# A change to a kernel

A Trainium2 kernel in raw Bass. Each change is traced through the code before it is run; then its result is given, and at the end why.

## The inputs

From the reference program:

~~~python
kernel_name = 'mk_xattn_ffn_d2_seqx_r4_af35d9'
~~~

The reference program's inputs, by name, type and shape:

~~~text
x: float32 [1, 2048, 256]
ctx_1024: float32 [1, 1601, 256]
mask_Bx1x1xS2_ff1: float32 [1, 1, 1, 1601]
mask_BxS2_bf0: bool [1, 1601]
L0_xattn_wq: float32 [256, 256]
L0_xattn_bq: float32 [256]
L0_xattn_wk: float32 [256, 256]
L0_xattn_bk: float32 [256]
L0_xattn_wv: float32 [256, 256]
L0_xattn_bv: float32 [256]
L0_xattn_wo: float32 [256, 256]
L0_xattn_bo: float32 [256]
L0_ffn_g_shared: float32 [256]
L0_ffn_W1_s: float32 [2, 256, 1024]
L0_ffn_b1_s: float32 [2, 1024]
L0_ffn_W2_s: float32 [2, 1024, 256]
L0_ffn_b2_s: float32 [2, 256]
L0_ffn_g_routed: float32 [256]
L0_ffn_W1_r: float32 [8, 256, 1024]
L0_ffn_b1_r: float32 [8, 1024]
L0_ffn_W2_r: float32 [8, 1024, 256]
L0_ffn_b2_r: float32 [8, 256]
L0_ffn_centroids: float32 [256, 8]
L1_xattn_Wq: float32 [256, 256]
L1_xattn_bq: float32 [256]
L1_xattn_Wk: float32 [256, 256]
L1_xattn_bk: float32 [256]
L1_xattn_Wv: float32 [256, 256]
L1_xattn_bv: float32 [256]
L1_xattn_Wo: float32 [256, 256]
L1_xattn_bo: float32 [256]
L1_ffn_theta: float32 [256, 256]
L1_ffn_phi: float32 [256, 256]
L1_ffn_theta_noise: float32 [256, 256]
L1_ffn_phi_noise: float32 [256, 256]
~~~

## The kernel

This version passes the check below. Parts that the changes do not touch are left out, as marked.

~~~python
import concourse.bass as bass
from concourse import mybir
from contextlib import ExitStack
F32 = mybir.dt.float32
BF16 = mybir.dt.bfloat16
F16 = mybir.dt.float16
F32R = mybir.dt.float32r
U8 = mybir.dt.uint8
ALU = mybir.AluOpType
ACT = mybir.ActivationFunctionType
AX = mybir.AxisListType
P = 128
# ... lines 13 to 22 left out
NC = S // CH
TPC = CH // P
GROUP = 32
QH = P // GROUP
NQ = H // QH
UNITS = NC * NQ
PARTS = 2
PRODUCTS = ((0, 0), (0, 1), (1, 0))
HALF = P // 2
BLOCK_HEADS = P // HD
E_S, E_R = 2, 8
NE = E_S + E_R
HID = 1024
HT = HID // P
KCH = [(n, min(CH, KV - n)) for n in range(0, KV, CH)]
BCH = [(n, CH) for n in range(0, KV - CH, CH)] + [(KV - 66, 66)]
K_STACK = [0, 0, 1]
Q_STACK = [0, 1, 0]
SHIFT_ROW = HD * len(K_STACK)
MASK_ROW = SHIFT_ROW + PARTS
STACK = MASK_ROW + PARTS
WSCALE = 64.0
SAFE_SCORE = 68.0
LAMBDA = 3.0
PIECE = DH * HID // 2
HPIECE = PIECE // 2
EARLY = 2
PRE_LOADS = 16 * 6
AHEAD = 2
KEYS_AHEAD = 2
HB = 4
V_FIRST = (0, 9)
V_MORE = (0, 11)
V_LATE = 2
CUTS = NE * 4 * 2
CUTS_OF = [0] + [7] * (NQ - 1) + [5] * (UNITS - NQ - 1) + [4]
FIRST_CUT = [sum(CUTS_OF[:u]) for u in range(UNITS + 1)]
assert FIRST_CUT[-1] == CUTS
C_RING = 3
T = 128
COPIED = (1, 2, 3, 5, 6, 7)
MAX_STEPS = 2 * S // T + E_R - 1
SLOTS = (MAX_STEPS + 3) * T
FILLS = 14
WARM = 24
LN_EPS = 1e-5
RMS_EPS = float(2.0 ** -23)
ROUND = 1.5 * 2.0 ** 23
PAIRS = 2 * KT
S_RING = 3
# ... lines 73 to 78 stand in the diff
    pass
def m_of(t):
    return KLAST if t == KT - 1 else P
def side_pieces(layer):
    order = []
    for c in range(NC + 1):
        done, ahead = c >= 1, c + 1 < NC
        turns = [("turn", c + 1, 0), ("turn", c + 1, 1)] if ahead else []
        outs = [("out", c - 1, 0), ("out", c - 1, 1)] if done else []
        asked = [("query", c + 1, 0), ("query", c + 1, 1)] if ahead else []
        back = [("xturn", c - 1, 0), ("xturn", c - 1, 1)] if done else []
        if layer == 0:
            order += outs + turns + asked[:1] + back + asked[1:] + ([("logit", c - 1, 0)] if done else [])
        else:
            order += turns + outs if c >= 1 else outs + turns
            order += asked + back + ([("wave", c - 1, i) for i in range(TPC)] if done else [])
    return {name: n for n, name in enumerate(order)}
def attention(nc, g, layer):
    w = g.attn[layer]
    first = layer == 0
    at = side_pieces(layer)
    with ExitStack() as es:
        sb = lambda name, shape, dt: es.enter_context(nc.sbuf_tensor(f"{name}_{layer}", shape, dt))
        sem = lambda name: nc.alloc_semaphore(name=f"{name}_{layer}")
        kst = sb("kst", [P, H // 2, KV + 1], F32)
        v = sb("v", [P, KT, NQ, QH, GROUP], F32)
        prob = sb("prob", [P, P_RING, QH, CH], F32)
        late_base = nc.sbuf_base
        late = sb("late", [P, 14 * CH], F32)
        xn = sb("xn", [P, TPC, D], F32)
        xpT = sb("xpT", [P, PARTS, DH, CH], F16)
        qparts = sb("qparts", [P, DH, PARTS, CH], F32R)
        scratch_base = nc.sbuf_base
        scratch = sb("scratch", [P, CH], F32)
        amat = nc.alloc_sbuf_tensor_at(f"amat_{layer}", [P, DH, P], F32R, offset=scratch_base)
        maskparts = nc.alloc_sbuf_tensor_at(f"maskparts_{layer}", [KT, PARTS, P], F32R, offset=scratch_base + DH * P * 4)
        wqp = sb("wqp", [P, PARTS, DH, D], F16)
        wo = sb("wo", [P, DH, D], F32)
        bo = sb("bo", [P, D], F32)
        bvp = sb("bvp", [P, DH], F32)
        bqk = g.bqk[layer]
        stats = sb("stats", [P, TPC, 6], F32)
        mv = sb("mv", [P, TPC, 2], F32)
        rstd = sb("rstd", [P, TPC], F32)
        ostats = sb("ostats", [P, TPC, 6], F32)
        omv = sb("omv", [P, TPC, 2], F32)
        ovar, orstd, orms, opow, oscale, ogrow, oshift = (
            sb(n, [P, TPC], F32) for n in ("ovar", "orstd", "orms", "opow", "oscale", "ogrow", "oshift"))
# ... lines 127 to 163 left out
        on = late[:, 4 * CH:6 * CH].rearrange("p (i d) -> p i d", d=D)
# ... lines 165 to 170 left out
            zeros = late[:, 10 * CH:11 * CH]
        else:
            power = late[:, 6 * CH:14 * CH].rearrange("p (t d) -> p t d", d=D)
            back0 = qparts[:].bitcast(F32).rearrange("p o r (n d) -> p (o r n) d", d=D)
            back = g.ctxT[:].rearrange("p h k -> p (h k)")[:, 0:GATHERS * D].rearrange("p (n d) -> p n d", d=D)
        banks = g.banks
        score = [banks[:, 2 * i:2 * i + 2, :] for i in range(S_RING)]
        outp = [banks[:, 2 * S_RING + i, :] for i in range(2)]
        turn = [score[0][:, 0, :], score[0][:, 1, :]]
        pj = [score[1][:, 0, :], score[1][:, 1, :], score[2][:, 0, :]]
        nrm = score[2][:, 1, :]
        slow_score = [banks[:, 4 * i:4 * i + 4, :].rearrange("p b s -> p (b s)") for i in range(2)]
        tailbank = [score[0][:, 0, :], score[0][:, 1, :], score[1][:, 0, :], score[1][:, 1, :]]
        x_loaded = [sem(f"x_loaded{c}") for c in range(NC)]
        wq_loaded, wk_loaded, wv_loaded, wo_loaded = (sem(n) for n in ("wq_loaded", "wk_loaded", "wv_loaded", "wo_loaded"))
        ctx_loaded = [sem(f"ctx_loaded{n}") for n in range(len(KCH))]
        mask_loaded, zero_ready = sem("mask_loaded"), sem("zero_ready")
        prepared, sel_ready, v_cleared, mask_step, maskt_ready, heads_ready = (
            sem(n) for n in ("prepared", "sel_ready", "v_cleared", "mask_step", "maskt_ready", "heads_ready"))
        mask_stored, shift_stored, b_loaded, q_stored = (sem(n) for n in ("mask_stored", "shift_stored", "b_loaded", "q_stored"))
        shifts_loaded, m_shifted = sem("shifts_loaded"), sem("m_shifted")
        k_loaded = [sem(f"k_loaded{q}") for q in range(NQ)]
        q_loaded = [sem(f"q_loaded{b}") for b in range(Q_RING)]
        turned, untangled, projected, high_ready, k_split = (
            sem(n) for n in ("turned", "untangled", "projected", "high_ready", "k_split"))
        brow_ready, a_done, a_ready, product_ready, normed, sized = (
            sem(n) for n in ("brow_ready", "a_done", "a_ready", "product_ready", "normed", "sized"))
        widest_ready, flag_step, v_projected, v_ready = (
            sem(n) for n in ("widest_ready", "flag_step", "v_projected", "v_ready"))
        stat_step, var_ready, rstd_ready, xn_ready, q_split = (
            sem(n) for n in ("stat_step", "var_ready", "rstd_ready", "xn_ready", "q_split"))
        scores_done, exp_done, pv_done = sem("scores_done"), sem("exp_done"), sem("pv_done")
        bv_loaded, bo_loaded = sem("bv_loaded"), sem("bo_loaded")
        out_read, chain_step, hpk_done = sem("out_read"), sem("chain_step"), sem("hpk_done")
        side_done, side_free = sem("side_done"), sem("side_free")
        bo_added, ostat_step, ovar_ready, pool_step, orstd_ready, oscale_step = (
            sem(n) for n in ("bo_added", "ostat_step", "ovar_ready", "pool_step", "orstd_ready", "oscale_step"))
        on_ready, evac_step = sem("on_ready"), sem("evac_step")
        wq_high, wq_split, bias_ready, turn_high, m_high = (
            sem(n) for n in ("wq_high", "wq_split", "bias_ready", "turn_high", "m_high"))
        if first:
            early_hidden, early_gelu, early_split = (sem(n) for n in ("early_hidden", "early_gelu", "early_split"))
            rows_step, rows_ready, rows_stored, xhl_stored = (
                sem(n) for n in ("rows_step", "rows_ready", "rows_stored", "xhl_stored"))
            gain_loaded, gain_ready, high_done, piece_done, cent_step, logit_step = (
                sem(n) for n in ("gain_loaded", "gain_ready", "high_done", "piece_done", "cent_step", "logit_step"))
            gate_ready = sem("gate_ready")
            piece_loaded = [sem(f"piece_loaded{i}") for i in range(C_RING)]
            piece_stored = [sem(f"piece_stored{i}") for i in range(C_RING)]
            filled = sem("filled")
        else:
            gathered = [sem(f"gathered{c}") for c in range(NC)]
            added, power_ready, rooted, final_done, out_stored = (
                sem(n) for n in ("added", "power_ready", "rooted", "final_done", "out_stored"))
            tail_step, tail_high, squared = (sem(n) for n in ("tail_step", "tail_high", "squared"))
        m_added, m_stat, m_var, m_rstd, m_xn, m_turned, m_copied, m_query, m_split, m_qstored = (
            sem(f"m_{n}") for n in ("added", "stat", "var", "rstd", "xn", "turned", "copied", "query", "split", "qstored"))
        m_gathered, m_mask, m_loaded, m_scored, m_topped, m_part, m_parts, m_stored, m_weight, m_step, m_kstored, m_qloaded = (
            sem(f"m_{n}") for n in ("gathered", "mask", "loaded", "scored", "topped", "part", "parts", "stored", "weight", "step", "kstored", "qloaded"))
        block = es.enter_context(nc.Block())
        keys = [("k", o, n) for o in range(DH) for n in range(len(KCH))]
        bounds = [("y", o, n) for o in range(DH) for n in range(len(BCH))]
        queries = [("q", o, 0) for o in range(DH)]
        jobs = keys + queries + bounds
        job = {name: n for n, name in enumerate(jobs)}
        done_before = 0 if first else KEYS_AHEAD
        highs = [j for j in jobs if j[0] != "y"]
        high = {name: n for n, name in enumerate(highs)}
        NCT = DH * len(KCH) if first else 0
        def safe_is_off(eng):
            eng.wait_ge(flag_step, 3)
            return eng.If(eng.value_load(g.safe[:], min_val=0, max_val=1) == 0)
        def lanes_of(a, s):
            return slice(HALF * a + s, HALF * a + SHIFT_ROW, len(K_STACK))
        def stack_rows(dram, part, quad, k0, k1):
            o, half = quad // 2, quad % 2
            rows = dram[part, o * P:(o + 1) * P, k0:k1]
            return rows.rearrange("(r t i a) k -> t a r i k", r=HD, t=2, a=2)[half]
        def unit_of(name, c, i):
            return {"out": NQ * (c + 1) + i, "turn": NQ * (c - 1) + (first or c == 1), "query": NQ * (c - 1) + 1 + i + first,
                    "xturn": NQ * (c + 1) + 2,
                    "logit": NQ * (c + 1) + 3, "wave": NQ * (c + 1) + 2 + min(i, 1)}[name]
        def side_bank(name, c, i):
            u = unit_of(name, c, i)
            return outp[(u + 1) % 2] if u < UNITS else tailbank[at[name, c, i] % len(tailbank)]
        def packed(c, i):
            return scratch[:] if i == 0 and c % 2 else hpk[:, i, :]
        def loads_of(u):
            b, n = u % Q_RING, u // Q_RING
            return Q_FIRST[b] + Q_LOADS * n if b < NQ else Q_LOADS * (n + 1)
        def sides_before(u):
            return sum(unit_of(*name) < u for name in at)
        def piece_of(k):
            e = (E_R, E_R + 1, *range(E_R))[k // 8]
            return e, k // 2 % 4, k % 2
        def stored_by(i, k):
            return 16 * len(range(i, k, C_RING))
        def beside(b):
            return v[:].rearrange("p t (i b) j n -> p t b i j n", b=2)[:, :, b, :, :, HD * (1 - b):HD * (2 - b)]
        def operands(c):
            return g.xhl[:, c] if c == NC - 1 else xhl
        def load_keys(eng, quad, groups):
            for s in groups:
# ... lines 274 to 282 left out
        def gather(pool, into, c, n, signal):
            t, k = c * TPC + n // 2, n % 2
            pool.indirect_dma_start(out=into[:, n, :], out_offset=None, in_=g.result_dram,
                                    in_offset=bass.IndirectOffsetOnAxis(ap=g.slot[:, k, t:t + 1], axis=0)).then_inc(signal, 16)
        @block.sync
        def _(sp):
# ... lines 289 to 347 left out
            def load_first_shifts(signal):
                for a in range(2):
                    for u in range(NQ):
                        rows = g.shift_dram[:, u * QH:(u + 1) * QH, 0:CH].rearrange("p (i a) k -> a p i k", a=2)
                        sp.dma_start(qst[HALF * a + SHIFT_ROW:HALF * a + STACK, u, :, :], rows[a]).then_inc(signal, 16)
# ... lines 353 to 488 left out
            if first:
                store_operands(NC - 1)
                sp.wait_ge(rows_stored, 16 * NC)
                sp.wait_ge(g.w0_loaded, 16)
            else:
                for c in range(NC - 1):
                    sp.wait_ge(final_done, c + 1)
                    sp.dma_start(g.out[c * CH:(c + 1) * CH, :].rearrange("(t p) d -> p t d", p=P),
                                 g.x[:, c * TPC:(c + 1) * TPC, :]).then_inc(out_stored, 16)
                for i in range(TPC):
                    t = (NC - 1) * TPC + i
                    sp.wait_ge(final_done, NC + i)
                    sp.dma_start(g.out[t * P:(t + 1) * P, :], g.x[:, t, :]).then_inc(out_stored, 16)
                sp.wait_ge(out_stored, 16 * (NC - 1 + TPC))
        @block.gpsimd
        def _(pool):
            def clear_values():
                for b in range(2):
                    nc.gpsimd.memset(beside(b), 1.0).then_inc(v_cleared, 1)
            def load_projection():
                pool.dma_start(bo[:], w.bo.rearrange("(a n) -> a n", a=1).broadcast_to([P, D])).then_inc(bo_loaded, 16)
                for b in range(2):
                    for j in range(QH):
                        pool.dma_start(wo[GROUP * j + HD * b:GROUP * j + HD * (b + 1), :, :],
                                     w.wo.rearrange("(i b j r) n -> b j r i n", i=DH, b=2, j=QH)[b, j]).then_inc(wo_loaded, 16)
                with nc.allow_non_contiguous_dma("a bias per row of values"):
                    for b in range(2):
                        for j in range(QH):
                            pool.dma_start(bvp[GROUP * j + HD * b:GROUP * j + HD * (b + 1), :],
                                           w.bv.rearrange("(i b j r) -> b j r i", i=DH, b=2, j=QH)[b, j]).then_inc(bv_loaded, 16)
            if first:
                nc.gpsimd.memset(g.ident[:], 0.0).then_inc(prepared, 1)
                pool.wait_ge(prepared, 1)
                nc.gpsimd.affine_select(out=g.ident[:], in_=g.ident[:], compare_op=ALU.not_equal, fill=1.0,
                                        base=0, pattern=[[-1, P]], channel_multiplier=1).then_inc(prepared, 1)
                nc.gpsimd.memset(g.expo[:], -0.5).then_inc(sel_ready, 1)
                nc.gpsimd.memset(g.lane[:], 1.0).then_inc(sel_ready, 1)
                pool.wait_ge(sel_ready, 2)
                nc.gpsimd.affine_select(out=g.lane[:], in_=g.lane[:], compare_op=ALU.is_ge, fill=0.0, base=0,
                                        pattern=[[-GROUP, QH]], channel_multiplier=1).then_inc(sel_ready, 1)
                pool.wait_ge(sel_ready, 3)
                nc.gpsimd.affine_select(out=g.lane[:], in_=g.lane[:], compare_op=ALU.is_ge, fill=0.0, base=HD - 1,
                                        pattern=[[GROUP, QH]], channel_multiplier=-1).then_inc(sel_ready, 1)
            nc.gpsimd.memset(maskt[:] if first else masku8[:], 1.0 if first else 0).then_inc(maskt_ready, 1)
            if first:
                clear_values()
            if not first:
                for n in range(GATHERS):
                    if n == 2:
# ... lines 538 to 543 stand in the diff
            def add_bias(c):
                pool.wait_ge(xn_ready, TPC * (c + 1))
                nc.gpsimd.tensor_tensor(g.x[:, c * TPC:(c + 1) * TPC, :], g.x[:, c * TPC:(c + 1) * TPC, :],
                                        bo[:].unsqueeze(1).broadcast_to([P, TPC, D]), ALU.add).then_inc(bo_added, 1)
            def scales(c):
                n = 6 * c
                pool.wait_ge(ovar_ready, c + 1)
                if not first:
                    nc.gpsimd.tensor_tensor(orstd[:], ovar[:], g.expo[:], ALU.pow).then_inc(orstd_ready, 1)
                    return
                nc.gpsimd.tensor_tensor(orstd[:], ovar[:], g.expo[:], ALU.pow).then_inc(pool_step, 1)
                pool.wait_ge(pool_step, n + 1)
                nc.gpsimd.tensor_tensor(opow[:], omv[:, :, 1], orstd[:], ALU.mult).then_inc(pool_step, 1)
                pool.wait_ge(pool_step, n + 2)
                nc.gpsimd.tensor_tensor(opow[:], opow[:], orstd[:], ALU.mult).then_inc(pool_step, 1)
                pool.wait_ge(pool_step, n + 3)
                nc.gpsimd.tensor_scalar(opow[:], opow[:], RMS_EPS, None, ALU.add).then_inc(pool_step, 1)
                pool.wait_ge(pool_step, n + 4)
                nc.gpsimd.tensor_tensor(oscale[:], opow[:], g.expo[:], ALU.pow).then_inc(pool_step, 1)
                pool.wait_ge(pool_step, n + 5)
                nc.gpsimd.tensor_tensor(orms[:], opow[:], oscale[:], ALU.mult).then_inc(pool_step, 1)
                pool.wait_ge(pool_step, n + 6)
                nc.gpsimd.tensor_tensor(oscale[:], oscale[:], orstd[:], ALU.mult).then_inc(orstd_ready, 1)
            def fill_slots():
                for quad in range(NQ):
                    pool.wait_ge(k_loaded[quad], 16 * K_LOADS)
                nc.gpsimd.memset(zeros, 0.0).then_inc(filled, 1)
                pool.wait_ge(filled, 1)
                for n in range(FILLS):
                    pool.wait_ge(pv_done, KT + 3 * n)
                    r0, per = n * (SLOTS // FILLS), SLOTS // FILLS // P
                    pool.dma_start(g.slot_dram[r0:r0 + per * P, :].rearrange("(p r) n -> p r n", p=P),
                                   zeros.bitcast(F16)[:, 0:2 * D].unsqueeze(1).broadcast_to([P, per, 2 * D])).then_inc(g.slots_filled, 16)
                sure = 2 * S
                pool.dma_start(g.result_dram[sure:MAX_STEPS * T, :].rearrange("(p r) n -> p r n", p=P),
                               zeros[:, 0:D].unsqueeze(1).broadcast_to([P, (MAX_STEPS * T - sure) // P, D])).then_inc(g.slots_filled, 16)
            def split_rows(c):
                pool.wait_ge(on_ready, TPC * (c + 1))
                if c >= 1:
                    pool.wait_ge(rows_stored, 16 * c)
                nc.gpsimd.tensor_copy(xrows[:, :, 0, :], on).then_inc(rows_step, 1)
                pool.wait_ge(rows_step, c + 1)
                nc.gpsimd.tensor_tensor(xrows[:, :, 1, :], on, xrows[:, :, 0, :], ALU.subtract).then_inc(rows_ready, 1)
            if first:
                pool.wait_ge(mask_loaded, 32)
                nc.gpsimd.tensor_scalar(maskt[:], maskt[:], 4e9 * WSCALE, -4e9 * WSCALE, ALU.mult, ALU.add).then_inc(mask_step, 1)
            root_of_variance(0, var_ready, rstd_ready)
            if first:
                for c in range(1, NC):
                    pool.dma_start(g.x[:, c * TPC:(c + 1) * TPC, :],
                                   g.x_in[c * CH:(c + 1) * CH, :].rearrange("(t p) d -> p t d", p=P)).then_inc(x_loaded[c], 16)
            load_projection()
            pool.wait_ge(sized, 6)
            nc.gpsimd.partition_all_reduce(widest[:], sizes[:], P, bass.bass_isa.ReduceOp.max).then_inc(widest_ready, 1)
            with safe_is_off(pool):
                for c in range(1, NC):
                    if not first:
                        pool.wait_ge(v_ready, KT)
                        if c >= 2:
                            pool.wait_ge(m_added, GATHERS * (c - 1))
                        for n in range(GATHERS):
                            gather(pool, back, c, n, m_gathered)
                    pool.wait_ge(m_var, c)
                    nc.gpsimd.tensor_tensor(rstd[:], mv[:, :, 1], g.expo[:], ALU.pow).then_inc(m_rstd, 1)
                if not first:
                    pool.wait_ge(m_added, GATHERS * (NC - 1))
# ... lines 610 to 616 stand in the diff
                if c + 1 < NC:
                    root_of_variance(c + 1, var_ready, rstd_ready)
                    add_bias(c + 1)
                if first and c == 0:
                    fill_slots()
# ... lines 622 to 628 stand in the diff
                        split_rows(c - 1)
            scales(NC - 1)
            if first:
                split_rows(NC - 1)
                pool.wait_ge(g.slots_filled, 16 * (FILLS + 1))
            else:
                for c in range(NC):
                    pool.wait_ge(gathered[c], 16 * GATHERS)
        @block.scalar
        def _(act):
            if first:
                for n in range(KV // CH):
                    act.dma_start(ctx[:, n * TPC:(n + 1) * TPC, :],
                                  g.ctx[n * CH:(n + 1) * CH, :].rearrange("(t p) d -> p t d", p=P)).then_inc(ctx_loaded[n], 16)
                act.dma_start(ctx[0:KLAST, KT - 1, :], g.ctx[(KT - 1) * P:KV, :]).then_inc(ctx_loaded[KV // CH], 16)
            def scale_bias():
                loaded(wq_loaded, 32)
                nc.scalar.activation(bqrow[:, 1, :], bqrow[:, 0, :], ACT.Copy, scale=1.0 / LAMBDA).then_inc(brow_ready, 1)
            def untangle_context(n):
                act.wait_ge(turned, n + 1)
                n0, wd = KCH[n // DH]
                nc.scalar.activation(g.ctxT[:, n % DH, n0:n0 + wd], turn[n % 2][:, 0:wd], ACT.Copy).then_inc(untangled, 1)
            def high_weights():
                loaded(wq_loaded, 32)
                nc.scalar.activation(wqp[:, 0], wq, ACT.Copy, scale=WSCALE).then_inc(wq_high, 1)
            def untangle_queries():
                for h in range(DH):
                    act.wait_ge(turned, NCT + h + 1)
                    nc.scalar.activation(xpT[:, 0, h, :], turn[h], ACT.Copy).then_inc(turn_high, 1)
            def high_part(kind, o, n):
                if job[kind, o, n] >= done_before:
                    act.wait_ge(projected, job[kind, o, n] + 1 - done_before)
                if kind == "k":
                    n0, wd = KCH[n]
                    dst, bias = kparts[:, o, 0, n0:n0 + wd], bqk[:, 1, o:o + 1]
                else:
                    act.wait_ge(bias_ready, 1)
                    wd = CH
                    dst, bias = qparts[:, o, 0, :], bqk[:, 0, o:o + 1]
                nc.scalar.activation(dst, pj[job[kind, o, n] % 3][:, 0:wd], ACT.Identity, bias=bias).then_inc(high_ready, 1)
            def loaded(signal, count):
                act.wait_ge(signal if first else g.pre_loaded, count if first else PRE_LOADS)
            def values(t):
                m = m_of(t)
                act.wait_ge(v_projected, t + 1)
                for b in range(2):
                    src = outp[t % 2][0:m, 0:D].rearrange("p (i b j r) -> p b i j r", i=2, b=2, j=QH)[:, b]
                    dst = v[0:m, t, :, :, :].rearrange("p (i b) j n -> p b i j n", b=2)[:, b, :, :, HD * b:HD * (b + 1)]
                    ins = nc.scalar.activation(dst, src, ACT.Copy)
                    if b:
                        ins.then_inc(v_ready, 1)
            loaded(b_loaded, 32)
            for n in range(len(KCH)):
                if first:
                    untangle_context(DH * n)
                    untangle_context(DH * n + 1)
                if n:
                    high_part("k", 0, n - 1)
# ... lines 687 to 707 left out
            for t in range(V_MORE[layer], KT):
                if t == KT - V_LATE:
                    nc.scalar.activation(warm[0:1, 0:1], bqk[0:1, 0, 0:1], ACT.Exp, scale=0.0)
                values(t)
            act.wait_ge(v_ready, KT)
            for u in range(UNITS):
                for n in range(PAIRS):
                    G, t, m = u * PAIRS + n, u * KT + n // 2, m_of(n // 2)
                    act.wait_ge(scores_done, G + 1)
                    if n % 2 == 0 and t >= P_RING:
                        act.wait_ge(pv_done, t - P_RING + 1)
                    nc.scalar.activation(prob[0:m, t % P_RING, 2 * (n % 2):2 * (n % 2) + 2, :],
                                         score[G % S_RING][0:m, :, :], ACT.Exp, scale=0.25 / WSCALE).then_inc(exp_done, 1)
            if first:
                act.wait_ge(g.b1_loaded, 16)
                nc.scalar.activation(g.b1[0:1, 1, 0:1], g.b1[0:1, 0, 0:1], ACT.Gelu)
                for k in range(EARLY * HT):
                    act.wait_ge(early_hidden, k + 1)
                    if k >= HB:
                        act.wait_ge(early_split, k - HB + 1)
                    for dst in (g.hid[:, k % HB, :], g.hh[:, k // HT, k % HT, :]):
                        nc.scalar.activation(dst, banks[:, HB + k % HB, :], ACT.Gelu, bias=g.b1[:, 0, k % HT:k % HT + 1],
                                             scale=1.0 / WSCALE).then_inc(early_gelu, 1)
            if not first:
                def root(a, b):
                    act.wait_ge(power_ready, b)
                    nc.scalar.activation(power[:, a:b, :], power[:, a:b, :], ACT.Sqrt, scale=1.0 / WSCALE ** 2).then_inc(rooted, 1)
                c = NC - 1
                for n in range(c):
                    root(n * TPC, (n + 1) * TPC)
                for h in range(DH):
                    act.wait_ge(side_done, at["xturn", c, h] + 1)
                    nc.scalar.activation(xpT[:, 0, h, :], side_bank("xturn", c, h), ACT.Copy).then_inc(tail_high, 1)
                for i in range(TPC):
                    act.wait_ge(side_done, at["wave", c, i] + 1)
                    if i >= 2:
                        act.wait_ge(power_ready, c * TPC + i - 1)
                    nc.scalar.activation(square[i % 2], side_bank("wave", c, i), ACT.Square).then_inc(squared, 1)
                    if i:
                        root(c * TPC + i - 1, c * TPC + i)
                root(NT - 1, NT)
        @block.vector
        def _(dve):
            def statistics(c, source, sums, moments, step, n):
                for i in range(TPC):
                    nc.vector.bn_stats(sums[:, i, :], source[:, c * TPC + i, :]).then_inc(step, 1)
                for i in range(TPC):
                    dve.wait_ge(step, n + i + 1)
                    nc.vector.bn_aggr(moments[:, i, :], sums[:, i, :]).then_inc(step, 1)
                dve.wait_ge(step, n + 2 * TPC)
            def combine(c, source, signal, sums, base):
                dve.wait_ge(signal, 16 * GATHERS * (1 if signal is not m_gathered else c))
                for n in range(GATHERS):
                    t, k = c * TPC + n // 2, n % 2
                    if k:
                        dve.wait_ge(sums, base + n)
                    nc.vector.scalar_tensor_tensor(g.x[:, t, :], source[:, n, :], g.weight[:, k, t:t + 1], g.x[:, t, :],
                                                   ALU.mult, ALU.add).then_inc(sums, 1)
                dve.wait_ge(sums, base + GATHERS)
            def query_statistics(c):
                if first:
                    dve.wait_ge(x_loaded[c], 16)
                else:
                    combine(c, back0 if c == 0 else back, gathered[c], added, GATHERS * c)
                statistics(c, g.x, stats, mv, stat_step, 2 * TPC * c)
                nc.vector.tensor_scalar_add(mv[:, :, 1], mv[:, :, 1], LN_EPS).then_inc(var_ready, 1)
            def normalise(c):
                dve.wait_ge(rstd_ready, c + 1)
                for i in range(TPC):
                    nc.vector.tensor_scalar(xn[:, i, :], g.x[:, c * TPC + i, :], mv[:, i, 0:1], rstd[:, i:i + 1],
                                            ALU.subtract, ALU.mult).then_inc(xn_ready, 1)
            def split_weights():
                dve.wait_ge(b_loaded if first else g.pre_loaded, 32 if first else PRE_LOADS)
                nc.vector.tensor_scalar_mul(bqk[:, 0, :], bqk[:, 0, :], WSCALE).then_inc(bias_ready, 1)
                dve.wait_ge(wq_high, 1)
                nc.vector.scalar_tensor_tensor(wqp[:, 1], wq, WSCALE, wqp[:, 0], ALU.mult, ALU.subtract).then_inc(wq_split, 1)
            def low_turned():
                for h in range(DH):
                    dve.wait_ge(turn_high, h + 1)
                    nc.vector.tensor_tensor(xpT[:, 1, h, :], turn[h], xpT[:, 0, h, :], ALU.subtract).then_inc(untangled, 1)
            def low_part(kind, o, n):
                dve.wait_ge(high_ready, high[kind, o, n] + 1)
                if kind == "k":
                    n0, wd = KCH[n]
                    top_, low_, bias = (kparts[:, o, 0, n0:n0 + wd].bitcast(F32), kparts[:, o, 1, n0:n0 + wd], bqk[:, 1, o:o + 1])
                else:
                    wd = CH
                    top_, low_, bias = qparts[:, o, 0, :].bitcast(F32), qparts[:, o, 1, :], bqk[:, 0, o:o + 1]
                nc.vector.scalar_tensor_tensor(low_, pj[job[kind, o, n] % 3][:, 0:wd], bias, top_,
                                               ALU.add, ALU.subtract).then_inc(k_split if kind == "k" else q_split, 1)
            def bound_product(o, n):
                n0, wd = BCH[n]
                i = o * len(BCH) + n
                dve.wait_ge(projected, job["y", o, n] + 1 - done_before)
                if i >= 2:
                    dve.wait_ge(normed, i - 1)
                nc.vector.tensor_tensor(product[:, i % 2, 0:wd], pj[job["y", o, n] % 3][:, 0:wd], kparts[:, o, 0, n0:n0 + wd].bitcast(F32),
                                        ALU.mult).then_inc(product_ready, 1)
            def largest(o):
                dve.wait_ge(normed, len(BCH) * (o + 1))
                nc.vector.reduce_max(sizes[0:3 * GROUP, o:o + 1], nrm[0:3 * GROUP, 0:CH], AX.X).then_inc(sized, 1)
                nc.vector.reduce_max(sizes[3 * GROUP:P, o:o + 1], nrm[3 * GROUP:P, 0:BCH[-1][1]], AX.X).then_inc(sized, 1)
            nc.vector.memset(zrow, 1.0).then_inc(zero_ready, 1)
            dve.wait_ge(zero_ready, 1)
            nc.vector.memset(zrow[0:PARTS * H, :], 0.0).then_inc(zero_ready, 1)
            nc.vector.memset(sizes[:], 0.0).then_inc(sized, 1)
            dve.wait_ge(sized, 1)
            if not first:
                for b in range(2):
                    nc.vector.memset(beside(b), 1.0).then_inc(v_cleared, 1)
            if first:
                dve.wait_ge(prepared, 2)
                own = g.ownhead[:].rearrange("p (r j) -> p r j", j=BLOCK_HEADS)
                nc.vector.reduce_sum(own[:, 0, :], g.ident[:].rearrange("p (r j) -> p j r", j=BLOCK_HEADS), AX.X).then_inc(heads_ready, 1)
                dve.wait_ge(heads_ready, 1)
# ... lines 823 to 829 left out
                query_statistics(0)
            def mask_parts():
                dve.wait_ge(mask_step, 1)
                nc.vector.tensor_copy(maskparts[:, 0, :], maskt[:]).then_inc(mask_step, 1)
                dve.wait_ge(mask_step, 2)
                nc.vector.tensor_tensor(maskparts[:, 1, :], maskt[:], maskparts[:, 0, :].bitcast(F32), ALU.subtract).then_inc(mask_step, 1)
                dve.wait_ge(mask_step, 3)
                nc.vector.scalar_tensor_tensor(maskt[:], maskt[:], -1.0, maskt[:], ALU.mult, ALU.max).then_inc(mask_step, 1)
                dve.wait_ge(mask_step, 4)
                nc.vector.reduce_max(sizes[0:KT, 2:3], maskt[:], AX.X).then_inc(sized, 1)
            def bound_matrix():
                if first:
                    dve.wait_ge(heads_ready, 3)
                dve.wait_ge(a_done, 1)
                nc.vector.tensor_tensor(amat[:], nrm[:, 0:D].rearrange("p (o n) -> p o n", o=DH),
                                        g.ownhead[:].unsqueeze(1).broadcast_to([P, DH, P]), ALU.mult).then_inc(a_ready, 1)
            mask_parts()
            if first:
                normalise(0)
            for n in range(len(KCH)):
                low_part("k", 0, n)
            split_weights()
            if first:
                low_turned()
            for n in range(len(KCH)):
                low_part("k", 1, n)
            if not first:
                bound_matrix()
                query_statistics(0)
            else:
                bound_matrix()
            if not first:
                normalise(0)
                low_turned()
            for name in queries:
                low_part(*name)
            for _, o, n in bounds:
                bound_product(o, n)
                if n == len(BCH) - 1:
                    largest(o)
            dve.wait_ge(widest_ready, 1)
            nc.vector.tensor_scalar(flags[:, 0:2], widest[0:1, 0:2], 16.0 * SAFE_SCORE ** 2 / (D + LAMBDA ** 2), None, ALU.is_le).then_inc(flag_step, 1)
            nc.vector.tensor_scalar(flags[:, 2:3], widest[0:1, 2:3], 0.0, None, ALU.is_le).then_inc(flag_step, 1)
            dve.wait_ge(flag_step, 2)
            nc.vector.tensor_reduce(g.safe[:], flags[:, 0:3], AX.X, ALU.min).then_inc(flag_step, 1)
            with safe_is_off(dve):
                nc.vector.memset(g.marker[:], 0.0).then_inc(m_split, DH)
                for c in range(1, NC):
                    if first:
                        dve.wait_ge(x_loaded[c], 16)
                    else:
                        combine(c, back, m_gathered, m_added, GATHERS * (c - 1))
                    statistics(c, g.x, stats, mv, m_stat, 2 * TPC * (c - 1))
                    nc.vector.tensor_scalar_add(mv[:, :, 1], mv[:, :, 1], LN_EPS).then_inc(m_var, 1)
                    dve.wait_ge(m_rstd, c)
                    for i in range(TPC):
                        nc.vector.tensor_scalar(xn[:, i, :], g.x[:, c * TPC + i, :], mv[:, i, 0:1], rstd[:, i:i + 1],
                                                ALU.subtract, ALU.mult).then_inc(m_xn, 1)
                    for h in range(DH):
                        n = DH * (c - 1) + h + 1
                        dve.wait_ge(m_turned, n)
                        nc.vector.tensor_copy(xpT[:, 0, h, :], banks[:, h, :]).then_inc(m_high, 1)
                        dve.wait_ge(m_high, n)
                        nc.vector.tensor_tensor(xpT[:, 1, h, :], banks[:, h, :], xpT[:, 0, h, :], ALU.subtract).then_inc(m_copied, 1)
                    dve.wait_ge(q_stored, 16 * DH)
                    if c >= 2:
                        dve.wait_ge(m_qstored, 16 * DH * (c - 1))
                    for o in range(DH):
                        n = DH * (c - 1) + o + 1
                        dve.wait_ge(m_query, n)
                        nc.vector.tensor_scalar(qparts[:, o, 0, :], banks[:, DH + o, :], bqk[:, 0, o:o + 1], None, ALU.add).then_inc(m_step, 1)
                        dve.wait_ge(m_step, n)
                        nc.vector.scalar_tensor_tensor(qparts[:, o, 1, :], banks[:, DH + o, :], bqk[:, 0, o:o + 1],
                                                       qparts[:, o, 0, :].bitcast(F32), ALU.add, ALU.subtract).then_inc(m_split, 1)
                if not first:
                    nc.vector.memset(g.weight[:, :, TPC:NT], 0.0).then_inc(m_weight, 1)
                    dve.wait_ge(m_weight, 1)
                nc.vector.memset(g.marker[:], 0.0).then_inc(m_topped, 2)
                dve.wait_ge(m_topped, 2)
                with dve.Fori(0, H) as h:
                    for t in range(NT):
                        dve.wait_ge(m_scored, h * NT + (t + 1))
                        nc.vector.reduce_max(top[:, 0, t:t + 1], slow_score[t % 2][:, 0:KV], AX.X).then_inc(m_topped, 1)
                    dve.wait_ge(m_topped, h * NT + (NT + 2))
                    nc.vector.tensor_scalar_mul(top[:, 1, :], top[:, 0, :], -1.0).then_inc(m_part, 1)
                    dve.wait_ge(m_part, h * 2 + 1)
                    nc.vector.tensor_copy(topparts[:, 0, :], top[:, 1, :]).then_inc(m_part, 1)
                    dve.wait_ge(m_part, h * 2 + 2)
                    nc.vector.tensor_tensor(topparts[:, 1, :], top[:, 1, :], topparts[:, 0, :].bitcast(F32), ALU.subtract).then_inc(m_parts, 1)
                    dve.wait_ge(m_stored, h * (16 * PARTS) + 16 * PARTS)
            step = [0]
            def take(name, c, i):
                dve.wait_ge(side_done, at[name, c, i] + 1)
                return side_bank(name, c, i)
            def finish(u):
                c, q = u // NQ, u % NQ
                i, b = q // 2, q % 2
                dve.wait_ge(pv_done, KT * (u + 1))
                nc.vector.tensor_copy(osum, outp[u % 2]).then_inc(out_read, 1)
                dve.wait_ge(out_read, u + 1)
                nc.vector.memset(g.marker[:], 0.0)
                nc.vector.stream_shuffle(spread, osum, [HD * (1 - b)] * GROUP).then_inc(chain_step, 1)
                dve.wait_ge(chain_step, 3 * u + 1)
# ... lines 933 to 942 left out
            def cut(k):
                e, q, _ = piece_of(k)
# ... lines 945 to 1208 left out
        def _(pe):
# ... lines 1210 to 1318 left out
            for i, (_, o, n) in enumerate(bounds):
# ... lines 1320 to 1403 left out
            def turn_tokens(name, c, h, source):
                bank = begin(name, c, h)
                for i in range(TPC):
                    last = nc.tensor.transpose(bank[:, i * P:(i + 1) * P], source[:, i, h * P:(h + 1) * P], g.ident[:])
# ... lines 1408 to 1518 left out
def experts(nc, g):
# ... lines 1520 to 1529 left out
    with ExitStack() as es:
        sb = lambda name, shape, dt: es.enter_context(nc.sbuf_tensor(f"{name}_d", shape, dt))
        sem = lambda name: es.enter_context(nc.semaphore(f"{name}_d"))
# ... lines 1533 to 1538 left out
        before = sb("before", [P, (g.pre_at - nc.sbuf_base) // 4], F32)
# ... lines 1540 to 1597 left out
        def load_weights(eng, b, e, q, signal):
            eng.dma_start(w[b][:, q].rearrange("p a n -> p (a n)"), g.w_dram[e, q]).then_inc(signal, 16)
        @block.sync
        def _(sp):
# ... lines 1602 to 1634 left out
        def _(pool):
# ... lines 1636 to 1638 left out
            nc.gpsimd.affine_select(out=lower[:], in_=lower[:], compare_op=ALU.is_gt, fill=0.0, base=0,
                                    pattern=[[1, E_R], [-1, E_R]], channel_multiplier=0).then_inc(tables, 1)
            nc.gpsimd.affine_select(out=earlier[:], in_=every[:], compare_op=ALU.is_gt, fill=0.0, base=0,
# ... lines 1642 to 1660 left out
        def _(act):
# ... lines 1662 to 1706 left out
        def _(dve):
# ... lines 1708 to 1842 left out
        def _(pe):
# ... lines 1844 to 1939 left out
def program(nc, a, out):
# ... lines 1941 to 1966 left out
    with ExitStack() as es:
# ... lines 1968 to 1989 left out
        base = nc.sbuf_base + PARTS * DH * 2 * D * 2
        over = lambda name, shape, dt, at: nc.alloc_sbuf_tensor_at(name, shape, dt, offset=base + at)
# ... lines 1992 to 2032 left out
~~~

## The check

Each version is built for the chip and then run in the instruction-level simulator with its race detector on. The run must end, and the outputs must be finite and agree with the reference within bounds. A version can fail by a data race, a semaphore race, a deadlock, NaN or inf, wrong values, a read of memory that it has not written, or a refusal by the build. The simulator fills memory that was never written with NaN and refuses most reads of bytes that still belong to an earlier tile.

## Change 1, to the kernel above

~~~diff
--- before.py
+++ after.py
@@ -73,6 +73,7 @@
 P_RING = 3
 Q_RING = 5
 GATHERS = 2 * TPC
+IN_FLIGHT = 2
 WAVE_AT = (2, 3, 5, 6, 8, 9)
 TWO_PI = 6.283185307179586
 class Core:
@@ -538,6 +539,10 @@
                         pool.wait_ge(mask_loaded, 32)
                         nc.gpsimd.tensor_scalar(maskt[:], masku8[:], -4e30 * WSCALE, None, ALU.mult).then_inc(mask_step, 1)
                     gather(pool, back0, 0, n, gathered[0])
+            def paced_gather(c, n):
+                if n >= IN_FLIGHT:
+                    pool.wait_ge(gathered[c], 16 * (n - IN_FLIGHT + 1))
+                gather(pool, back, c, n, gathered[c])
             def root_of_variance(c, ready, done):
                 pool.wait_ge(ready, c + 1)
                 nc.gpsimd.tensor_tensor(rstd[:], mv[:, :, 1], g.expo[:], ALU.pow).then_inc(done, 1)
@@ -610,7 +615,7 @@
             if not first:
                 pool.wait_ge(v_ready, KT)
                 for n in range(GATHERS):
-                    gather(pool, back, 1, n, gathered[1])
+                    paced_gather(1, n)
             pool.wait_ge(bo_loaded, 16)
             add_bias(0)
             for c in range(NC):
@@ -622,7 +627,7 @@
                 if not first and 2 <= c + 2 < NC:
                     pool.wait_ge(added, GATHERS * (c + 2))
                     for n in range(GATHERS):
-                        gather(pool, back, c + 2, n, gathered[c + 2])
+                        paced_gather(c + 2, n)
                 if c >= 1:
                     scales(c - 1)
                     if first:
~~~

### Trace

1. The diff, hunk by hunk.
   - Hunk 1 adds the Python constant `IN_FLIGHT = 2`. No memory is touched.
   - Hunk 2 adds `paced_gather(c, n)` on the Pool queue: for `n >= 2` it waits on `gathered[c]` for `16 * (n - 1)`, then issues `gather(pool, back, c, n, gathered[c])`.
   - Hunk 3 replaces the chunk 1 gathers with `paced_gather(1, n)`.
   - Hunk 4 replaces the gathers of chunk c + 2 with `paced_gather(c + 2, n)`.
   - Touched: `back` (a view of `g.ctxT`), `g.result_dram`, `g.slot`, semaphores `gathered[1..NC-1]`. Only the layer with `not first` runs these lines.

2. Names and scope. `paced_gather` is defined inside the Pool block after the `back0` loop, at the indentation of `root_of_variance`. It reads `back`, `gathered` and `GATHERS`, defined in the `else` branch for the second layer. In the first layer the function is defined but never called, so the missing names do no harm. The free variable `pool` is the block's argument. The build finds nothing undefined.

3. Values by hand. `GATHERS = 2 * TPC`, and `TPC = CH // P`. Banks hold CH fp32 values, and `turn_tokens` places TPC blocks of P in one bank, so CH is 512 at most; `HB` and `tailbank` fit TPC = 4, hence GATHERS = 8. The trips for chunk 1 are:
   - n = 0: issue, no wait. n = 1: issue, no wait.
   - n = 2: wait `gathered[1] >= 16`. Issued so far: 2 gathers, total possible 32.
   - n = 4: wait 48 with 4 issued, total 64.
   - n = 7: wait 96 with 7 issued, total 112.
   Every threshold is below what has already been issued, so no wait depends on a later instruction of the same queue.

4. What can meet the wait at n = 2? Two gathers are in flight, both raising `gathered[1]` by 16. The Trainium skill's DMA page says a DMA runs on up to 16 engines, each posting +1 as its own share lands, and that with two DMAs in flight on one semaphore an early engine completion of the second can fill the count for the first. So at `gathered[1] >= 16`, the sixteen can be, for example, 10 from gather 0 and 6 from gather 1. The wait is for an intermediate value that different increments can meet.

5. Does the original have such a wait? The consumer is `combine`: `dve.wait_ge(signal, 16 * GATHERS * ...)`, which for `gathered[c]` is 128, the full total. No increment is left beyond it, so it is met only by all eight. The end wait `pool.wait_ge(gathered[c], 16 * GATHERS)` is also the total. For `m_gathered` the waits are at 128 times c, and Pool waits for `m_added` at `GATHERS * (c - 1)` before issuing chunk c when c >= 2, so each of those is also a full total of what was issued. In `back0`, eight gathers are issued on `gathered[0]` without an intermediate wait.

6. Do other passing lines wait on a shared semaphore at a partial value with more in flight? `pool.wait_ge(bo_loaded, 16)` has one DMA behind it. `out_stored` is awaited at its total, `16 * (NC - 1 + TPC)`. `split_rows` waits `rows_stored` at `16 * c`, and the store of chunk c needs `rows_ready` raised afterwards, so no later store is in flight then. The `k_loaded[quad]` loads are waited at `16 * K_LOADS`; their issue lines are left out. None shown is a partial wait with two outstanding DMAs.

7. Is the wait harmless because no data hangs on it? Gather 2 writes `back[:, 2, :]`, disjoint from slots 0 and 1, and reads `g.result_dram` and `g.slot`, which nobody here writes. So there is no data race whichever gather filled the count. The check, however, names a semaphore race as a wait that different increments can meet, independent of memory. With the pair unordered at n = 2, that description fits exactly. Issue order on the Pool queue does not order completion: the same page states that two DMAs through one engine are not ordered in their writes, and nothing orders them across the 16.

8. Deadlock and data for hunk 4. `pool.wait_ge(added, GATHERS * (c + 2))` stands before the loop; at c = 0 it asks 16, meaning chunks 0 and 1 are combined, so `back` is free to be overwritten. Pool then blocks until chunk 2's gather 5 lands before doing `scales`. The gathers need only the DMA engines, so the delay ends; there is no cycle. Each chunk has its own semaphore, and `added` still guards `back`. The suspicion of a hang closes there.

9. Slow path. Inside `safe_is_off` the plain `gather` with `m_gathered` remains. It uses another semaphore and is unaffected by the pacing.

10. Weighing. Numbers, bounds, space and liveness all hold, and the outputs would be right. The fault is the partial wait `16 * (n - IN_FLIGHT + 1)` while a second gather raises the same semaphore, first met at chunk 1, n = 2. It is present on every schedule, since gather 1 is always issued before the wait with nothing ordering it after gather 0. The forecast is that the race detector reports a semaphore race on `gathered[1]` in the second layer.

Verdict before the run: it fails with a semaphore race (chance of passing: 8 in 100).

### Result

The version failed with a semaphore race.

~~~text
SemaphoreRace: Pool (I-11668) waits for semaphore $220 gathered1_1 >= 16, which can be met by Pool (I-11662) (incremented it to 16) and also by Pool (I-11665) (incremented it to 32): on hardware the wait may pass after either.
~~~

## Trying a fix

Steps 4 and 10 found it: Pool's wait `gathered1_1 >= 16` at n = 2 follows I-11662 and I-11665, either of which can meet it. Waits at full totals of issued gathers would repair it; mending `paced_gather` cures both callers without new semaphores.

~~~diff
--- before.py
+++ after.py
@@ -541,6 +541,6 @@
                     gather(pool, back0, 0, n, gathered[0])
             def paced_gather(c, n):
-                if n >= IN_FLIGHT:
-                    pool.wait_ge(gathered[c], 16 * (n - IN_FLIGHT + 1))
+                if n and n % IN_FLIGHT == 0:
+                    pool.wait_ge(gathered[c], 16 * n)
                 gather(pool, back, c, n, gathered[c])
             def root_of_variance(c, ready, done):
~~~

Waits now stand before gathers 2, 4 and 6 at 32, 64 and 96, each the total issued so far. Every later increment is ordered after its wait, so the race closes while at most two paced gathers stay in flight. No semaphore or memory is added, and each wait needs only issued DMAs. The remaining risk is another fault hidden behind this first message, which looks small. Chance of passing: 94 in 100.

The patched version passed the check.

The run confirms, for the checker, that waits at 32, 64 and 96 close the race and that no other fault was hidden behind it; the patched version was not run on a chip. The patch cures the fault and holds the limit of two. It gives up the sliding window: gather 2 now waits for gather 1 as well as gather 0, so gathers go in pairs and each next pair starts with none in flight.

## Why change 1 failed

A wait is safe from an increment it does not count when that increment is ordered after the wait, or after the increments the wait counted. Gather 1's completion was ordered after neither. Before the change no wait on `gathered[c]` stood between a chunk's gathers, and `combine` waited for their full total.

On a chip the early wait would let more than two gathers be in flight, but the printed code hangs no data on it: destinations `into[:, n, :]` are disjoint, and `combine` still waits for `16 * GATHERS`, the full total. By the code only the checker objects; not run on a chip.

The trace in hindsight. Step 4 decided it, and step 7 rightly separates this from a data race, since the result is awaited at the full total. Step 2 is false in a detail that changes nothing: `paced_gather` reads `IN_FLIGHT`, not `GATHERS`, and `GATHERS` is a module-level constant, not a name of the `else` branch. Step 7 credits the check with a definition of a semaphore race, but the check only lists the term; the definition matches the message. Step 3's value of 8 rests on an inference, because the lines that set CH are left out, and so do the patch's waits at 32, 64 and 96; the failure needs only GATHERS above 2. Step 5 says that the `back0` gathers have no intermediate wait, but `pool.wait_ge(mask_loaded, 32)` stands before gather 2; only a wait on `gathered[0]` is absent. Step 8 says that Pool blocks until gather 5 lands, but by step 4's own reasoning gather 6 can supply part of the 96; the absence of a cycle does not depend on this. Step 6 on `rows_stored` rests on left-out store lines. The result confirms the semaphore race as the first failure, and the patched version, which still holds Pool back between gathers, shows no deadlock in the check from pacing in pairs.

To carry over. When a change adds a wait for part of a semaphore's total to limit DMAs in flight, check whether a second unordered DMA already raises the same semaphore. Each such wait should equal everything issued on that semaphore so far, unless every increment it leaves out is ordered after the ones it counts. Issuing in batches gives that with one semaphore; a sliding window needs one semaphore per in-flight slot.
